# A change to a kernel

A Trainium2 kernel in Tile for eight cores. Each change is traced through the code before it is run; then its result is given, and at the end why.

## The reference

~~~python
import numpy as np
import jax
import jax.numpy as jnp
def _softmax(x, axis=-1):
    return jax.nn.softmax(x, axis=axis)
def _gelu(x):
    return jax.nn.gelu(x, approximate=True)
def _silu(x):
    return jax.nn.silu(x)
def _sigmoid(x):
    return jax.nn.sigmoid(x)
def _layernorm(x, axis=-1, eps=1e-05):
    m = jnp.mean(x, axis=axis, keepdims=True)
    v = jnp.var(x, axis=axis, keepdims=True)
    return (x - m) / jnp.sqrt(v + eps)
def _scatter_add(tgt, idx, src, axis=0):
    return tgt.at[idx].add(src)
def _segment_sum(src, seg, n):
    return jax.ops.segment_sum(src, seg, n)
kernel_name = 'mk_adaln_ffn_d1_seqx_r4_7113fd'
def setup_float32(seed: int=0):
    np.random.seed(seed)
    _w = jnp.asarray
    def _rec_inputs():
        import jax
        import jax.numpy as jnp
        _rk = jax.random.key(0)
        x = -0.000125 + 0.9999 * jax.random.normal(jax.random.fold_in(_rk, 1), (128, 64, 256), jnp.float32)
        _lenS = 64 - jax.random.randint(jax.random.fold_in(_rk, 7), (128,), 0, max(1, 64 // 4) + 1, jnp.int32)
        _lenS2 = 64 - jax.random.randint(jax.random.fold_in(_rk, 8), (128,), 0, max(1, 64 // 4) + 1, jnp.int32)
        cond_1024 = -0.00493535 + 1.00056 * jax.random.normal(jax.random.fold_in(_rk, 11), (128, 256), jnp.float32)
        return (x, cond_1024)
    x, cond_1024 = _rec_inputs()
    def _L0_cond_setup():
        import jax, jax.numpy as jnp
        import numpy as np
        import math
        N, T, D, H = (64, 128, 256, 256)
        key = jax.random.key(0)
        k1, k2, k3, k4 = jax.random.split(key, 4)
        x = jax.random.normal(k1, (N, T, D), dtype=jnp.float32)
        h0 = jax.random.normal(k2, (N, H), dtype=jnp.float32)
        Wx = jax.random.normal(k3, (D, H), dtype=jnp.float32) / math.sqrt(D)
        Wh = jax.random.normal(k4, (H, H), dtype=jnp.float32) / math.sqrt(H)
        b = jnp.zeros((H,), dtype=jnp.float32)
        return {'x': x, 'h0': h0, 'Wx': Wx, 'Wh': Wh, 'b': b}
    _L0_cond_all = _L0_cond_setup()
    _L0_cond_in = {k: v for k, v in _L0_cond_all.items() if k in ('Wx', 'Wh', 'b')}
    del _L0_cond_all
    def _L0_ffn_setup():
        import jax, jax.numpy as jnp
        import numpy as np
        B, S, D, E = (2, 512, 256, 8)
        key = jax.random.key(0)
        ks = jax.random.split(key, 5)
        x = jax.random.normal(ks[0], (B, S, D), dtype=jnp.float32)
        router_w = jax.random.normal(ks[1], (E, D), dtype=jnp.float32) * 0.02
        router_b = jnp.zeros((E,), dtype=jnp.float32)
        expert_w = jax.random.normal(ks[2], (E, D, D), dtype=jnp.float32) * 0.02
        expert_b = jnp.zeros((E, D), dtype=jnp.float32)
        return {'x': x, 'router_w': router_w, 'router_b': router_b, 'expert_w': expert_w, 'expert_b': expert_b}
    _L0_ffn_all = _L0_ffn_setup()
    _L0_ffn_in = {k: v for k, v in _L0_ffn_all.items() if k in ('router_w', 'router_b', 'expert_w', 'expert_b')}
    del _L0_ffn_all
    return {'x': x, 'cond_1024': cond_1024, 'L0_cond_Wx': _L0_cond_in['Wx'], 'L0_cond_Wh': _L0_cond_in['Wh'], 'L0_cond_b': _L0_cond_in['b'], 'L0_ffn_router_w': _L0_ffn_in['router_w'], 'L0_ffn_router_b': _L0_ffn_in['router_b'], 'L0_ffn_expert_w': _L0_ffn_in['expert_w'], 'L0_ffn_expert_b': _L0_ffn_in['expert_b']}
def reference_float32(x, cond_1024, L0_cond_Wx, L0_cond_Wh, L0_cond_b, L0_ffn_router_w, L0_ffn_router_b, L0_ffn_expert_w, L0_ffn_expert_b):
    import jax
    import jax.numpy as jnp
    def _L0_cond_ref(x, h0, Wx, Wh, b):
        import jax, jax.numpy as jnp
        import numpy as np
        import math
        N, T, D, H = (64, 128, 256, 256)
        xW = jnp.einsum('ntd,dh->nth', x, Wx) + b
        def step(prev_h, xw_t):
            next_h = jnp.tanh(prev_h @ Wh + xw_t)
            return (next_h, next_h)
        _, hs = jax.lax.scan(step, h0, jnp.swapaxes(xW, 0, 1))
        return jnp.swapaxes(hs, 0, 1)
    def _L0_ffn_ref(x, router_w, router_b, expert_w, expert_b):
        import jax, jax.numpy as jnp
        import numpy as np
        B, S, D, E = (2, 512, 256, 8)
        logits = jnp.einsum('bsd,ed->bse', x, router_w) + router_b
        probs = jax.nn.softmax(logits, axis=-1)
        weights = jnp.max(probs, axis=-1)
        top1 = jnp.argmax(probs, axis=-1)
        y_all = jnp.einsum('bsd,eod->bseo', x, expert_w) + expert_b
        y = jnp.take_along_axis(y_all, top1[:, :, None, None], axis=2)[:, :, 0, :]
        out = y * weights[:, :, None]
        return out
    x = x + _L0_ffn_ref(_L0_cond_ref(x, cond_1024, L0_cond_Wx, L0_cond_Wh, L0_cond_b), L0_ffn_router_w, L0_ffn_router_b, L0_ffn_expert_w, L0_ffn_expert_b)
    return x
_drawn_inputs = setup_float32
def setup_float32(seed=0):
    import zlib
    import numpy as np
    out = dict(_drawn_inputs(seed))
    spreads = {'L0_cond_b': (0.0, 0.426),
     'L0_ffn_router_b': (0.0, 0.286),
     'L0_ffn_expert_b': (0.0, 0.457)}
    factors = {'cond_1024': 7.126}
    for name, (base, spread) in spreads.items():
        noise = np.random.default_rng([zlib.crc32(name.encode()), seed]).standard_normal(out[name].shape)
        drawn = base * np.exp(spread * noise) if base else spread * noise
        out[name] = jnp.asarray(drawn.astype(out[name].dtype))
    for name, factor in factors.items():
        out[name] = (out[name] * factor).astype(out[name].dtype)
    return out
def setup_inputs():
    return {k: jnp.asarray(v).astype(jnp.bfloat16) for k, v in setup_float32(0).items()}
def reference(**inputs):
    out = reference_float32(**{k: v.astype(jnp.float32) for k, v in inputs.items()})
    return jax.tree.map(lambda v: v.astype(jnp.bfloat16), out)
~~~

## The kernel

This version passes the check below.

~~~python
from contextlib import ExitStack
import concourse.bass as bass
import concourse.tile as tile
from concourse import mybir
from concourse.libnrt import get_dma_mask_from_physical, logical_to_physical_core_id, PhysicalAddress
from concourse.masks import make_identity
BF = mybir.dt.bfloat16
F32 = mybir.dt.float32
U32 = mybir.dt.uint32
AF = mybir.ActivationFunctionType
ALU = mybir.AluOpType
ET = mybir.EngineType
N, T, D, E = 16, 64, 256, 8
TB = 8
HS = 3
NB = T // TB
def input_shard_spec():
    ax = ("core_a", "core_b", "hbm")
    return {"x": (ax, None, None), "cond_1024": (ax, None)}
def kernel(tc, ins, outs):
    nc = tc.nc
    x, h0 = ins["x"], ins["cond_1024"]
    Wx, Wh, bvec = ins["L0_cond_Wx"], ins["L0_cond_Wh"], ins["L0_cond_b"]
    rw, rb = ins["L0_ffn_router_w"], ins["L0_ffn_router_b"]
    ew, eb = ins["L0_ffn_expert_w"], ins["L0_ffn_expert_b"]
    out = outs[0]
    with ExitStack() as st:
        cpool = st.enter_context(tc.sbuf_pool(name="const", bufs=1))
        wpool = st.enter_context(tc.sbuf_pool(name="work", bufs=2))
        mpool = st.enter_context(tc.sbuf_pool(name="mask", bufs=4))
        pacc = st.enter_context(tc.psum_pool(name="pacc", bufs=2))
        pmo = st.enter_context(tc.psum_pool(name="pmo", bufs=2))
        pmk = st.enter_context(tc.psum_pool(name="pmk", bufs=1))
        pms = st.enter_context(tc.psum_pool(name="pms", bufs=1))
        xs = cpool.tile([128, NB, D], BF, name="xs")
        xv = x.rearrange("n (b t) d -> b t n d", t=TB)
        wh = cpool.tile([128, 2, 256], BF, name="wh")
        wx = cpool.tile([128, 2, 256], BF, name="wx")
        h0s = cpool.tile([128, D], BF, name="h0s")
        brow = cpool.tile([128, 256], BF, name="brow")
        rrow = cpool.tile([128, E], BF, name="rrow")
        ebp = cpool.tile([128, D], BF, name="ebp")
        rws = cpool.tile([128, D], BF, name="rws")
        ews = [cpool.tile([128, 2, D], BF, name=f"ews{e}") for e in range(E)]
        ones = cpool.tile([128, 128], BF, name="ones")
        ident = cpool.tile([128, 128], BF, name="ident")
        zer = cpool.tile([128, 512], BF, name="zer")
        iota = cpool.tile([128, E], F32, name="iota")
        iotap = cpool.tile([128, 1], F32, name="iotap")
        iota8 = cpool.tile([128, E, 128], BF, name="iota8")
        bcol = cpool.tile([128, 2], F32, name="bcol")
        warm = cpool.tile([1, 8], F32, name="warm")
        nc.sync.dma_start(out=xs[:, 0, :], in_=xv[0])
        nc.vector.memset(zer[:], 0.0)
        nc.vector.memset(h0s[:], 0.0)
        nc.gpsimd.dma_start(out=h0s[0:N, :], in_=h0[:, :])
        nc.vector.memset(brow[:], 0.0)
        nc.vector.memset(warm[:], 0.0)
        nc.vector.memset(rrow[:], 0.0)
        nc.vector.memset(rws[:], 0.0)
        nc.vector.memset(ones[:], 0.0)
        nc.vector.memset(ones[0:1, :], 1.0)
        nc.vector.memset(ebp[:], 0.0)
        make_identity(nc, ident[:])
        nc.gpsimd.iota(iota[:], pattern=[[1, E]], base=0, channel_multiplier=0,
                       allow_small_or_imprecise_dtypes=True)
        nc.gpsimd.iota(iotap[:], pattern=[[0, 1]], base=0, channel_multiplier=1,
                       allow_small_or_imprecise_dtypes=True)
        nc.gpsimd.iota(iota8[:], pattern=[[1, E], [0, 128]], base=0, channel_multiplier=0,
                       allow_small_or_imprecise_dtypes=True)
        def load_x(eng, b):
            eng.dma_start(out=xs[:, b, :], in_=xv[b])
        nc.sync.dma_start(out=wx[:], in_=Wx.rearrange("(k p) h -> p k h", p=128))
        nc.scalar.dma_start(out=wh[:], in_=Wh.rearrange("(k p) h -> p k h", p=128))
        nc.sync.dma_start(out=brow[0:1, :], in_=bvec.rearrange("(o h) -> o h", o=1))
        def load_e(e):
            nc.sync.dma_start(out=ews[e][:], in_=ew[e].rearrange("(c p) d -> p c d", p=128))
        load_e(0)
        load_e(1)
        load_x(nc.sync, 1)
        for e in range(2, E):
            load_e(e)
        for b in range(2, NB):
            load_x(nc.sync, b)
        nc.gpsimd.dma_start(out=rws[0:E, :], in_=rw[:, :])
        nc.gpsimd.dma_start(out=rrow[0:1, :], in_=rb.rearrange("(o h) -> o h", o=1))
        nc.gpsimd.dma_start(out=ebp[0:E, :], in_=eb[:, :])
        nc.scalar.activation(out=warm[:], in_=warm[:], func=AF.Tanh)
        hT = [cpool.tile([128, 2, 128], BF, name=f"hT{b}") for b in range(NB)]
        h0T = cpool.tile([128, 2, N], BF, name="h0T")
        xTa = cpool.tile([128, 2, HS * N], BF, name="xTa")
        xT = [cpool.tile([128, 2, 128], BF, name=f"xT{b}") for b in range(2)]
        ewT = [cpool.tile([128, 2, D], BF, name=f"ewT{e}") for e in range(E)]
        rwT = cpool.tile([128, 2, E], BF, name="rwT")
        mine = [cpool.tile([128, D], BF, name=f"mine{b}") for b in range(NB)]
        stage = nc.dram_tensor("stage", [8 * N, T, D], BF)
        sv = stage[:, :, :].rearrange("(r n) (b t) d -> b r t n d", n=N, t=TB)
        stage6 = cpool.tile([128, TB, D], BF, name="stage6")
        acc = {}
        S = {}
        def XT(b, k):
            def f():
                if k == 0:
                    S[b, "xp"] = pmk.tile([128, 2, 128], BF, name="mk")
                nc.tensor.transpose(S[b, "xp"][:, k, :], xs[:, b, k * 128:(k + 1) * 128], ident[:])
            return f
        def XC(b, eng):
            def f():
                if eng is nc.scalar:
                    nc.scalar.copy(out=xT[b % 2][:], in_=S[b, "xp"][:])
                else:
                    eng.tensor_copy(xT[b % 2][:], S[b, "xp"][:])
            return f
        def AI(b, m):
            def f():
                a = acc[b, m] = pacc.tile([128, 128], F32, name=f"acc{m}")
                nc.scalar.activation(out=a[:], in_=zer[:, 0:128], func=AF.Identity, bias=bcol[:, m:m + 1])
            return f
        def XP(b, m, k, n=128):
            def f():
                st = b in ("a", 0, 1) and k == 0
                if st:
                    acc[b, m] = pacc.tile([128, 128], F32, name=f"acc{m}")
                src = xTa if b == "a" else xT[b % 2]
                nc.tensor.matmul(acc[b, m][:, 0:n], wx[:, k, m * 128:(m + 1) * 128], src[:, k, 0:n],
                                 start=st, stop=False, skip_group_check=True)
            return f
        def XB(b, m, n=128):
            def f():
                nc.tensor.matmul(acc[b, m][:, 0:n], brow[:, m * 128:(m + 1) * 128], ones[:, 0:n],
                                 start=False, stop=False, skip_group_check=True)
            return f
        def DM(key, n):
            def f():
                if key not in S:
                    S[key] = pmo.tile([128, D], F32, name="mo")
                for _ in range(n):
                    nc.tensor.matmul(S[key][:, 0:128], zer[:, 0:128], zer[:, 0:128], start=True, stop=True,
                                     skip_group_check=True)
            return f
        def BC():
            p = pms.tile([128, 2], F32, name="misc")
            for m in range(2):
                nc.tensor.matmul(p[:, m:m + 1], brow[:, m * 128:(m + 1) * 128], ones[:, 0:1],
                                 start=True, stop=True, skip_group_check=True)
            nc.vector.tensor_copy(bcol[:], p[:])
        def WT(e):
            def f():
                p = pmo.tile([128, 2, 256], BF, name="mo")
                for k in range(2):
                    for c in range(2):
                        nc.tensor.transpose(p[:, k, c * 128:(c + 1) * 128],
                                            ews[e][:, c, k * 128:(k + 1) * 128], ident[:])
                nc.vector.tensor_copy(ewT[e][:], p[:])
            return f
        def WR():
            p = pms.tile([128, 2, 128], BF, name="misc")
            for k in range(2):
                nc.tensor.transpose(p[:, k, :], rws[:, k * 128:(k + 1) * 128], ident[:])
            nc.vector.tensor_copy(rwT[:], p[:, :, 0:E])
        def LG(b):
            def f():
                p = pms.tile([128, E], F32, name="misc")
                for k in range(2):
                    nc.tensor.matmul(p[:], hT[b][:, k, :], rwT[:, k, :], start=(k == 0), stop=False)
                nc.tensor.matmul(p[:], ones[:], rrow[:], start=False, stop=True)
                v8 = wpool.tile([128, 8], F32, name="v8")
                i8 = wpool.tile([128, 8], U32, name="i8")
                ib = wpool.tile([128, 1], BF, name="ib")
                ex = wpool.tile([128, E], F32, name="ex")
                nc.vector.max(out=v8[:], in_=p[:])
                nc.vector.max_index(out=i8[:], in_max=v8[:], in_values=p[:])
                nc.vector.tensor_copy(ib[:], i8[:, 0:1])
                S[b, "ex"], S[b, "ib"] = ex, ib
                if b >= NB - 3:
                    i1 = wpool.tile([128, 1], F32, name="i1")
                    oh = wpool.tile([128, E], F32, name="oh")
                    nc.vector.tensor_copy(i1[:], i8[:, 0:1])
                    nc.vector.tensor_scalar(oh[:], iota[:], i1[:], None, op0=ALU.is_equal)
                    S[b, "oh"] = oh
                nc.vector.tensor_scalar(ex[:], v8[:], v8[:, 0:1], None, op0=ALU.subtract)
            return f
        def EX(b):
            def f():
                ss = wpool.tile([128, 1], F32, name="ss")
                w = wpool.tile([128, 1], F32, name="w")
                ex = S[b, "ex"]
                nc.scalar.activation(out=ex[:], in_=ex[:], func=AF.Exp, accum_out=ss[:])
                nc.vector.reciprocal(w[:], ss[:])
                S[b, "w"] = w
            return f
        def K(b, copy=True):
            def f():
                mk = pms.tile([128, 128], F32, name="misc")
                nc.tensor.matmul(mk[:], S[b, "ib"][:].to_broadcast([128, 128]), ident[:], start=True, stop=True)
                if not copy:
                    S[b, "ix"] = mk
                    return
                ix = S[b, "ix"] = wpool.tile([128, 128], BF, name="ix")
                nc.scalar.copy(out=ix[:], in_=mk[:])
            return f
        def OT(b, eng=nc.vector):
            def f():
                o = wpool.tile([128, 128], BF, name="ohT")
                eng.tensor_scalar(o[:], S[b, "ix"][:], iotap[:], None, op0=ALU.is_equal)
                S[b, "ohT"] = o
            return f
        def EQ(b, lo, hi):
            def f():
                n = hi - lo
                mq = mpool.tile([128, n, 128], BF, name=f"mq{lo}")
                nc.vector.tensor_tensor(out=mq[:], in0=S[b, "ix"][:].unsqueeze(1).to_broadcast([128, n, 128]),
                                        in1=iota8[:, lo:hi, :], op=ALU.is_equal)
                for e in range(lo, hi):
                    S[b, "mq", e] = (mq, e - lo)
            return f
        def MH(b, e, n=2, eng=nc.vector):
            def f():
                mq, i = S[b, "mq", e]
                mh = mpool.tile([128, 2, n, 128], BF, name=f"mh{e}_{n}")
                eng.tensor_tensor(
                    out=mh[:],
                    in0=hT[b][:].unsqueeze(2).to_broadcast([128, 2, n, 128]),
                    in1=mq[:, i:i + n, :].unsqueeze(1).to_broadcast([128, 2, n, 128]), op=ALU.mult)
                for j in range(n):
                    S[b, "mh", e + j] = (mh, j)
            return f
        def MX(b, e):
            def f():
                mh = mpool.tile([128, 2, 1, 128], BF, name=f"mx{e}")
                nc.vector.scalar_tensor_tensor(out=mh[:, :, 0, :],
                                               in0=S[b, "ix"][:].unsqueeze(1).to_broadcast([128, 2, 128]),
                                               scalar=float(e), in1=hT[b][:], op0=ALU.is_equal, op1=ALU.mult)
                S[b, "mh", e] = (mh, 0)
            return f
        def MO(b):
            if (b, "mo") not in S:
                S[b, "mo"] = pmo.tile([128, D], F32, name="mo")
                S[b, "new"] = True
            new, S[b, "new"] = S[b, "new"], False
            return S[b, "mo"], new
        def MB(b, lo, hi):
            def f():
                mo, new = MO(b)
                nc.tensor.matmul(mo[:, lo:hi], S[b, "ohT"][:], ebp[:, lo:hi],
                                 start=new, stop=False, skip_group_check=True)
            return f
        def M(b, i):
            def f():
                e, k = i // 2, i % 2
                mh, j = S[b, "mh", e]
                mo, new = MO(b)
                nc.tensor.matmul(mo[:], mh[:, k, j, :], ewT[e][:, k, :],
                                 start=new, stop=(i == 15), skip_group_check=True)
            return f
        def EP(b):
            def f():
                nc.vector.scalar_tensor_tensor(out=mine[b][:], in0=S[b, "mo"][:], scalar=S[b, "w"][:],
                                               in1=xs[:, b, :], op0=ALU.mult, op1=ALU.add)
            return f
        def Ms(b, lo, hi):
            return [M(b, i) for i in range(lo, hi)] if b >= 0 else []
        def SY(b, e, ks=range(2)):
            def f():
                if ks[0]:
                    pass
                elif e < 2 + 2 * (b == NB - 1) and b >= NB - 2:
                    S[b, "y", e] = pacc.tile([128, D], F32, name=f"acc{e % 2}")
                else:
                    S[b, "y", e] = pmk.tile([128, D], F32, name="mk")
                for k in ks:
                    nc.tensor.matmul(S[b, "y", e][:], hT[b][:, k, :], ewT[e][:, k, :], start=(k == 0), stop=(k == 1))
            return f
        def SZ(b, e):
            def f():
                z = S[b, "z", e] = wpool.tile([128, D], BF, name=f"z{e}")
                nc.scalar.activation(out=z[:], in_=S[b, "y", e][:], func=AF.Copy, scale=S[b, "oh"][:, e:e + 1])
            return f
        def ZS(b, i, j, o, eng=nc.vector):
            def f():
                t = S[b, "z", o] = wpool.tile([128, D], BF, name=f"z{o}")
                eng.tensor_tensor(out=t[:], in0=S[b, "z", i][:], in1=S[b, "z", j][:], op=ALU.add)
            return f
        def ZA(b, i):
            def f():
                A = S[b, "A"] = wpool.tile([128, D], F32, name="A")
                nc.vector.scalar_tensor_tensor(out=A[:], in0=S[b, "z", i][:], scalar=S[b, "w"][:], in1=xs[:, b, :],
                                               op0=ALU.mult, op1=ALU.add)
            return f
        def EA(b):
            def f():
                nc.vector.scalar_tensor_tensor(out=mine[b][:], in0=S[b, "mo"][:], scalar=S[b, "w"][:],
                                               in1=S[b, "A"][:], op0=ALU.mult, op1=ALU.add)
            return f
        M6 = [8, 9, 10, 11, 12, 13, 14, 15, 6, 7]
        def sched(b):
            s = [[] for _ in range(TB)]
            p, pp = b - 1, b - 2
            if b == 0:
                s[0] += [XT(0, 0), XT(0, 1), XC(0, nc.vector)]
                s[1] += [BC, WT(0)]
                s[2] += [XP(0, m, k) for m in range(2) for k in range(2)] + [XB(0, m) for m in range(2)]
                s[3] += [XT(1, 0), WT(1)]
                s[4] += [XT(1, 1), XC(1, nc.scalar), WT(2)]
                s[5] += [WT(3), XP(1, 0, 0), XP(1, 0, 1)]
                s[6] += [WR, WT(4), XP(1, 1, 0)]
                s[7] += [XP(1, 1, 1), XB(1, 0), XB(1, 1), WT(5)]
                return s
            if b == NB - 1:
                m6 = iter([M(p, i) for i in M6[:8]])
                nx = lambda n: [next(m6) for _ in range(n)]
                s[0] += [LG(p)] + Ms(pp, 10, 12)
                s[1] += Ms(pp, 12, 15)
                s[2] += [SY(p, 0, [0]), K(p), SY(p, 0, [1]), EQ(p, 4, 6), MH(p, 4), EQ(p, 6, 8), EQ(p, 3, 4), MH(p, 6),
                         MH(p, 3, 1), OT(p, nc.gpsimd)]
                s[3] += [SY(p, 1), SZ(p, 0)] + Ms(pp, 15, 16)
                s[4] += [SY(p, 2), SZ(p, 1), ZS(p, 0, 1, 4, nc.gpsimd), MB(pp, 0, 256), EA(pp)]
                s[5] += [SZ(p, 2)] + nx(3)
                s[6] += nx(3) + [ZS(p, 2, 4, 5), EX(p)]
                s[7] += nx(2)
                return s
            s[0] += [LG(p), AI(b + 1, 0)] + Ms(pp, 8, 10)
            s[1] += [XT(b + 1, 0), XT(b + 1, 1), XC(b + 1, nc.scalar)] + Ms(pp, 10, 12)
            s[2] += [K(p)] + Ms(pp, 12, 14)
            if b < NB - 2:
                s[2] += [EQ(p, 0, 2), MH(p, 0), EQ(p, 2, 4), MH(p, 2)]
            else:
                s[2] += [EQ(p, 1, 4), MH(p, 1, 1), MH(p, 2)]
            s[2] += [EQ(p, 4, 8), MH(p, 4), MH(p, 6, eng=nc.gpsimd), OT(p, nc.gpsimd)]
            s[3] += [XP(b + 1, 0, 0), XP(b + 1, 0, 1), AI(b + 1, 1)] + Ms(pp, 14, 16)
            s[4] += [EX(p)]
            if b == 1:
                for e in range(6, E):
                    s[e - 6] += [WT(e)]
                s[3] += [DM((0, "mo"), 3)]
                s[4] += [DM((0, "mo"), 2)]
                S[0, "new"] = True
            if pp >= 0:
                s[4] += [MB(pp, 0, 256), EP(pp)]
            if b == NB - 2:
                s[4] += [SY(p, 0, [0])]
            s[4] += [XP(b + 1, 1, 0), XP(b + 1, 1, 1)]
            if b < NB - 2:
                s[5] += Ms(p, 0, 3)
                s[6] += Ms(p, 3, 6)
                s[7] += Ms(p, 6, 8)
            else:
                s[5] += [SY(p, 0, [1])] + Ms(p, 2, 4)
                s[6] += Ms(p, 4, 7) + [SZ(p, 0)]
                s[7] += Ms(p, 7, 10) + [ZA(p, 0)]
            return s
        ov = out.rearrange("(r n) (b t) d -> b t n r d", n=N, t=TB)
        def send(b):
            rows = lambda ranks: slice(ranks[0] * N, (ranks[-1] + 1) * N)
            cols = slice(b * TB, (b + 1) * TB)
            groups = [(b, range(1, 8), 1)] if b != NB - 2 else [(NB, range(6, 8), 1), (b, range(1, 6), TB)]
            for arm in tc.SwitchCoreId(engines=[ET.Pool, ET.SP], n=128):
                rank = arm.logical % 8
                base = arm.logical - rank
                phys = lambda r: logical_to_physical_core_id(base + r, arm.node_id_4)
                if rank == 0:
                    cc.wait_entry_barrier(synchronizes=[])
                    nc.sync.dma_start(out=ov[b, :, :, 0, :], in_=mine[b][:])
                    for sem, ranks, n in groups:
                        tot = n * sum(get_dma_mask_from_physical(phys(r), arm.pa.phys).bit_count() for r in ranks)
                        src = stage[rows(ranks), cols, :] if n == 1 else stage6[rows(ranks)]
                        cc.wait_inc(cc.sems[sem], tot, acquire=[src])
                        nc.sync.dma_start(out=out[rows(ranks), cols, :], in_=src)
                else:
                    dst = phys(0)
                    mask = get_dma_mask_from_physical(arm.pa.phys, dst)
                    tgt = PhysicalAddress.from_phys(dst, node_id=arm.node_id_4)
                    sem, _, n = next(g for g in groups if rank in g[1])
                    if n == 1:
                        pieces = [(sv[b, rank], mine[b][:])]
                    else:
                        pieces = [(stage6[rank * N:(rank + 1) * N, t], mine[b][t * N:(t + 1) * N, :])
                                  for t in range(TB)]
                    for d, m in pieces:
                        cc.remote_dma(d, m, remote_sem=cc.sems[sem],
                                      pid=tgt.pnc, routing_id=tgt.rid, dma_engine_mask=mask)
        with tc.collective(replica_groups=[list(range(8))], shared_outs=[stage[:, :, :], stage6[:]], sems=NB + 1) as cc:
            with tc.manual_schedule(engines={ET.PE, ET.Activation, ET.DVE}):
                d = S["d"] = pmo.tile([128, 512], F32, name="mo")
                for _ in range(6):
                    nc.tensor.matmul(d[:], zer[:, 0:128], zer[:], start=True, stop=True)
                DM("d", 2)()
                p = pmk.tile([128, 2, HS * N], F32, name="mk")
                for k in range(2):
                    nc.tensor.matmul(p[:, k, :], xs[:, 0, k * 128:(k + 1) * 128], ident[:, 0:HS * N],
                                     start=True, stop=True, skip_group_check=True)
                nc.vector.tensor_copy(xTa[:], p[:])
                p = pms.tile([128, 2, N], F32, name="misc")
                for k in range(2):
                    nc.tensor.matmul(p[:, k, :], h0s[:, k * 128:(k + 1) * 128], ident[:, 0:N],
                                     start=True, stop=True, skip_group_check=True)
                nc.vector.tensor_copy(h0T[:], p[:])
                DM("d", 2)()
                for m in range(2):
                    for k in range(2):
                        XP("a", m, k, HS * N)()
                for m in range(2):
                    XB("a", m, HS * N)()
                for b in range(NB):
                    side = sched(b)
                    for t in range(TB):
                        if t == 0:
                            src = (lambda k: h0T[:, k, :]) if b == 0 else (lambda k: hT[b - 1][:, k, 112:128])
                        else:
                            src = lambda k: hT[b][:, k, (t - 1) * N:t * N]
                        sl = slice(t * N, (t + 1) * N)
                        ac = [acc["a" if b == 0 and t < HS else b, m] for m in range(2)]
                        for m in range(2):
                            for k in range(2):
                                nc.tensor.matmul(ac[m][:, sl], wh[:, k, m * 128:(m + 1) * 128], src(k),
                                                 start=False, stop=False, skip_group_check=True)
                            nc.scalar.activation(out=hT[b][:, m, sl], in_=ac[m][:, sl], func=AF.Tanh)
                        for f in side[t]:
                            f()
                    if b >= 2:
                        send(b - 2)
                b = NB - 1
                def ZI(b, e):
                    def f():
                        mo, new = MO(b)
                        nc.tensor.matmul(mo[:], ident[:], S[b, "z", e][:], start=new, stop=False,
                                         skip_group_check=True)
                    return f
                tail = [LG(b), SY(b, 0)] + [M(b - 1, i) for i in M6[8:]] + [MB(b - 1, 0, 256), ZI(b - 1, 5)]
                tail += [K(b, copy=False), MX(b, 5), EP(b - 1), lambda: send(b - 1), MX(b, 6), MX(b, 7), OT(b)]
                tail += [SZ(b, 0)]
                for e in range(1, 5):
                    tail += [SY(b, e), SZ(b, e)]
                tail += [ZS(b, 2, 3, 5), EX(b)] + Ms(b, 10, 12) + [ZI(b, 0), ZI(b, 1)] + Ms(b, 12, 16)
                tail += [MB(b, 0, 256), ZI(b, 5), ZI(b, 4), EP(b)]
                for f in tail:
                    f()
                send(b)
~~~

## The check

Each version is built for the chip and then run in the instruction-level simulator with its race detector on. The run must end, and the outputs must be finite and agree with the reference within bounds. A version can fail by a data race, a semaphore race, a deadlock, NaN or inf, wrong values, a read of memory that it has not written, or a refusal by the build. The simulator fills memory that was never written with NaN and refuses most reads of bytes that still belong to an earlier tile. Tile gives a tile its slot at its first write; tiles of one tag take their slots in the order in which the code first writes them, while other ready work may be reordered; a deadlock over slots is found when the kernel is built. The race detector takes semaphore waits and drains, with what follows from them, as order. Queue order serves between TensorE's matmuls and transposes, except in the row-tile case below; on another engine it does not order a compute instruction's write after an earlier compute instruction's read, whatever the distance. It also counts as data races, when nothing orders them, two engines on one PSUM bank and 32-partition quadrant, reads included; two matmuls from different row tiles of one tiling mode into one bank and quadrant; and two Pool instructions in which different Q7 cores both read or both write the same 16 partitions, the cores being counted from each operand's start partition. A wait on an engine's compute instruction covers its earlier compute instructions. Most reads of SBUF or PSUM bytes last written under another tensor's name are refused, padding included.

## Change 1, to the kernel above

~~~diff
--- before.py
+++ after.py
@@ -14,6 +14,7 @@
 TB = 8
 HS = 3
 NB = T // TB
+NS = [0] * (NB - 4) + [1, 2, 4, 4]
 def input_shard_spec():
     ax = ("core_a", "core_b", "hbm")
     return {"x": (ax, None, None), "cond_1024": (ax, None)}
@@ -45,7 +46,7 @@
         ones = cpool.tile([128, 128], BF, name="ones")
         ident = cpool.tile([128, 128], BF, name="ident")
         zer = cpool.tile([128, 512], BF, name="zer")
-        iota = cpool.tile([128, E], F32, name="iota")
+        iotau = cpool.tile([128, E], U32, name="iotau")
         iotap = cpool.tile([128, 1], F32, name="iotap")
         iota8 = cpool.tile([128, E, 128], BF, name="iota8")
         bcol = cpool.tile([128, 2], F32, name="bcol")
@@ -62,8 +63,7 @@
         nc.vector.memset(ones[0:1, :], 1.0)
         nc.vector.memset(ebp[:], 0.0)
         make_identity(nc, ident[:])
-        nc.gpsimd.iota(iota[:], pattern=[[1, E]], base=0, channel_multiplier=0,
-                       allow_small_or_imprecise_dtypes=True)
+        nc.gpsimd.iota(iotau[:], pattern=[[1, E]], base=0, channel_multiplier=0)
         nc.gpsimd.iota(iotap[:], pattern=[[0, 1]], base=0, channel_multiplier=1,
                        allow_small_or_imprecise_dtypes=True)
         nc.gpsimd.iota(iota8[:], pattern=[[1, E], [0, 128]], base=0, channel_multiplier=0,
@@ -170,15 +170,14 @@
                 ex = wpool.tile([128, E], F32, name="ex")
                 nc.vector.max(out=v8[:], in_=p[:])
                 nc.vector.max_index(out=i8[:], in_max=v8[:], in_values=p[:])
+                nc.vector.tensor_scalar(ex[:], v8[:], v8[:, 0:1], None, op0=ALU.subtract)
                 nc.vector.tensor_copy(ib[:], i8[:, 0:1])
                 S[b, "ex"], S[b, "ib"] = ex, ib
-                if b >= NB - 3:
-                    i1 = wpool.tile([128, 1], F32, name="i1")
+                if NS[b]:
                     oh = wpool.tile([128, E], F32, name="oh")
-                    nc.vector.tensor_copy(i1[:], i8[:, 0:1])
-                    nc.vector.tensor_scalar(oh[:], iota[:], i1[:], None, op0=ALU.is_equal)
+                    nc.vector.tensor_tensor(out=oh[:], in0=iotau[:], in1=i8[:, 0:1].to_broadcast([128, E]),
+                                            op=ALU.is_equal)
                     S[b, "oh"] = oh
-                nc.vector.tensor_scalar(ex[:], v8[:], v8[:, 0:1], None, op0=ALU.subtract)
             return f
         def EX(b):
             def f():
@@ -260,14 +259,11 @@
             return f
         def Ms(b, lo, hi):
             return [M(b, i) for i in range(lo, hi)] if b >= 0 else []
-        def SY(b, e, ks=range(2)):
-            def f():
-                if ks[0]:
-                    pass
-                elif e < 2 + 2 * (b == NB - 1) and b >= NB - 2:
-                    S[b, "y", e] = pacc.tile([128, D], F32, name=f"acc{e % 2}")
-                else:
-                    S[b, "y", e] = pmk.tile([128, D], F32, name="mk")
+        def SY(b, e, bank, ks=(0, 1)):
+            def f():
+                if ks[0] == 0:
+                    S[b, "y", e] = (pacc.tile([128, D], F32, name=bank) if bank[:3] == "acc" else
+                                    (pmk if bank == "mk" else pmo).tile([128, D], F32, name=bank))
                 for k in ks:
                     nc.tensor.matmul(S[b, "y", e][:], hT[b][:, k, :], ewT[e][:, k, :], start=(k == 0), stop=(k == 1))
             return f
@@ -292,7 +288,6 @@
                 nc.vector.scalar_tensor_tensor(out=mine[b][:], in0=S[b, "mo"][:], scalar=S[b, "w"][:],
                                                in1=S[b, "A"][:], op0=ALU.mult, op1=ALU.add)
             return f
-        M6 = [8, 9, 10, 11, 12, 13, 14, 15, 6, 7]
         def sched(b):
             s = [[] for _ in range(TB)]
             p, pp = b - 1, b - 2
@@ -307,53 +302,61 @@
                 s[7] += [XP(1, 1, 1), XB(1, 0), XB(1, 1), WT(5)]
                 return s
             if b == NB - 1:
-                m6 = iter([M(p, i) for i in M6[:8]])
-                nx = lambda n: [next(m6) for _ in range(n)]
-                s[0] += [LG(p)] + Ms(pp, 10, 12)
-                s[1] += Ms(pp, 12, 15)
-                s[2] += [SY(p, 0, [0]), K(p), SY(p, 0, [1]), EQ(p, 4, 6), MH(p, 4), EQ(p, 6, 8), EQ(p, 3, 4), MH(p, 6),
-                         MH(p, 3, 1), OT(p, nc.gpsimd)]
-                s[3] += [SY(p, 1), SZ(p, 0)] + Ms(pp, 15, 16)
-                s[4] += [SY(p, 2), SZ(p, 1), ZS(p, 0, 1, 4, nc.gpsimd), MB(pp, 0, 256), EA(pp)]
-                s[5] += [SZ(p, 2)] + nx(3)
-                s[6] += nx(3) + [ZS(p, 2, 4, 5), EX(p)]
-                s[7] += nx(2)
+                s[0] += [LG(p), M(pp, 13), M(pp, 14)]
+                s[1] += [M(pp, 15), MB(pp, 0, 256), EA(pp), SY(p, 0, "acc0", [0])]
+                s[2] += [K(p), SY(p, 0, "acc0", [1]), SY(p, 1, "acc1", [0])]
+                s[2] += [EQ(p, 4, 6), MH(p, 4), EQ(p, 6, 8), MH(p, 6), OT(p, nc.gpsimd)]
+                s[3] += [EX(p), SY(p, 1, "acc1", [1]), SY(p, 2, "mk"), SZ(p, 0)]
+                s[4] += [SY(p, 3, "mo"), SZ(p, 1), ZS(p, 0, 1, 4, nc.gpsimd)]
+                s[5] += Ms(p, 8, 11) + [SZ(p, 2)]
+                s[6] += [M(p, 11), MB(p, 0, 256), M(p, 12), SZ(p, 3), ZS(p, 2, 3, 5), ZS(p, 4, 5, 6), ZA(p, 6)]
+                s[7] += Ms(p, 13, 16)
                 return s
-            s[0] += [LG(p), AI(b + 1, 0)] + Ms(pp, 8, 10)
-            s[1] += [XT(b + 1, 0), XT(b + 1, 1), XC(b + 1, nc.scalar)] + Ms(pp, 10, 12)
-            s[2] += [K(p)] + Ms(pp, 12, 14)
-            if b < NB - 2:
-                s[2] += [EQ(p, 0, 2), MH(p, 0), EQ(p, 2, 4), MH(p, 2)]
-            else:
-                s[2] += [EQ(p, 1, 4), MH(p, 1, 1), MH(p, 2)]
-            s[2] += [EQ(p, 4, 8), MH(p, 4), MH(p, 6, eng=nc.gpsimd), OT(p, nc.gpsimd)]
-            s[3] += [XP(b + 1, 0, 0), XP(b + 1, 0, 1), AI(b + 1, 1)] + Ms(pp, 14, 16)
-            s[4] += [EX(p)]
+            L = iter([M(pp, i) for i in range(2 * NS[pp] + 9, 16)] + [MB(pp, 0, 256)] if pp >= 0 else [])
+            nx = lambda n: [f for f, _ in zip(L, range(n))]
+            s[0] += [LG(p), AI(b + 1, 0)] + nx(2)
+            s[1] += [XT(b + 1, 0), XT(b + 1, 1), XC(b + 1, nc.scalar)] + nx(2)
+            s[2] += [K(p)] + nx(2)
             if b == 1:
                 for e in range(6, E):
                     s[e - 6] += [WT(e)]
                 s[3] += [DM((0, "mo"), 3)]
                 s[4] += [DM((0, "mo"), 2)]
                 S[0, "new"] = True
-            if pp >= 0:
-                s[4] += [MB(pp, 0, 256), EP(pp)]
-            if b == NB - 2:
-                s[4] += [SY(p, 0, [0])]
+            n = NS[p]
+            if pp >= 0 and n == 2:
+                s[2] += [EA(pp)]
+            if n == 0:
+                s[2] += [EQ(p, 0, 2), MH(p, 0), EQ(p, 2, 4), MH(p, 2)]
+            elif n == 1:
+                s[2] += [EQ(p, 1, 4), MH(p, 1, 1), MH(p, 2)]
+            else:
+                s[2] += [EQ(p, 2, 4), MH(p, 2)]
+            s[2] += [EQ(p, 4, 8), MH(p, 4), MH(p, 6, eng=nc.gpsimd), OT(p, nc.gpsimd)]
+            s[3] += [XP(b + 1, 0, 0), XP(b + 1, 0, 1), AI(b + 1, 1)]
+            s[4] += [EX(p)]
+            if n < 2:
+                s[3] += nx(2)
+                if pp >= 0:
+                    s[4] += [EP(pp)]
+                if n:
+                    s[4] += [SY(p, 0, "mk")]
+                    s[6] += [SZ(p, 0), ZA(p, 0)]
+            else:
+                s[3] += [SY(p, 0, "mk")]
+                s[4] += [SY(p, 1, "mo")]
+                s[5] += [SZ(p, 0)]
+                s[6] += [SZ(p, 1), ZS(p, 0, 1, 2, nc.gpsimd)]
+                s[7] += [ZA(p, 2)]
             s[4] += [XP(b + 1, 1, 0), XP(b + 1, 1, 1)]
-            if b < NB - 2:
-                s[5] += Ms(p, 0, 3)
-                s[6] += Ms(p, 3, 6)
-                s[7] += Ms(p, 6, 8)
-            else:
-                s[5] += [SY(p, 0, [1])] + Ms(p, 2, 4)
-                s[6] += Ms(p, 4, 7) + [SZ(p, 0)]
-                s[7] += Ms(p, 7, 10) + [ZA(p, 0)]
+            for i in range(3):
+                s[5 + i] = Ms(p, 2 * n + 3 * i, 2 * n + 3 * i + 3) + s[5 + i]
             return s
         ov = out.rearrange("(r n) (b t) d -> b t n r d", n=N, t=TB)
         def send(b):
             rows = lambda ranks: slice(ranks[0] * N, (ranks[-1] + 1) * N)
             cols = slice(b * TB, (b + 1) * TB)
-            groups = [(b, range(1, 8), 1)] if b != NB - 2 else [(NB, range(6, 8), 1), (b, range(1, 6), TB)]
+            groups = [(b, range(1, 8), 1)]
             for arm in tc.SwitchCoreId(engines=[ET.Pool, ET.SP], n=128):
                 rank = arm.logical % 8
                 base = arm.logical - rank
@@ -426,13 +429,12 @@
                         nc.tensor.matmul(mo[:], ident[:], S[b, "z", e][:], start=new, stop=False,
                                          skip_group_check=True)
                     return f
-                tail = [LG(b), SY(b, 0)] + [M(b - 1, i) for i in M6[8:]] + [MB(b - 1, 0, 256), ZI(b - 1, 5)]
-                tail += [K(b, copy=False), MX(b, 5), EP(b - 1), lambda: send(b - 1), MX(b, 6), MX(b, 7), OT(b)]
-                tail += [SZ(b, 0)]
-                for e in range(1, 5):
-                    tail += [SY(b, e), SZ(b, e)]
-                tail += [ZS(b, 2, 3, 5), EX(b)] + Ms(b, 10, 12) + [ZI(b, 0), ZI(b, 1)] + Ms(b, 12, 16)
-                tail += [MB(b, 0, 256), ZI(b, 5), ZI(b, 4), EP(b)]
+                tail = [LG(b), EA(b - 1), lambda: send(b - 1), EX(b), SY(b, 0, "acc0"), SY(b, 1, "acc1"),
+                        SY(b, 2, "acc0", [0]), K(b, copy=False)]
+                tail += [MX(b, e) for e in range(4, E)] + [OT(b)]
+                tail += [SZ(b, 0), SZ(b, 1), SY(b, 2, "acc0", [1]), SZ(b, 2), SY(b, 3, "acc1"), SZ(b, 3)]
+                tail += [ZS(b, 0, 1, 4, nc.gpsimd)] + Ms(b, 8, 14) + [ZI(b, 4)] + Ms(b, 14, 16)
+                tail += [ZI(b, 2), ZI(b, 3), MB(b, 0, 256), EP(b)]
                 for f in tail:
                     f()
                 send(b)
~~~

### Trace

**Step 1. Hunks in order.**
- `NS = [0,0,0,0,1,2,4,4]`: experts of each block that go through `SY`/`SZ` instead of masks.
- `iota` F32 becomes `iotau` U32.
- `LG`: `ex` moves up; `i1` goes; `oh` compares `iotau` with broadcast `i8[:, 0:1]`.
- `SY` takes an explicit bank: `acc0`, `acc1`, `mk` or `mo`.
- `M6` goes.
- `sched`, last block: new order, four experts through `SY`, tags `z0`..`z6`.
- `sched`, other blocks: the remaining `M` and `MB` come from an iterator `L` through `nx`; `EA`/`EP` move.
- `send`: one group for every block; `stage6` and semaphore `NB` lose their use.
- tail: four experts through `SY`, four `MX`, one Pool `ZS`.

**Step 2. `oh` and `iotau`.** Who writes `iotau` before `LG` reads it? `nc.gpsimd.iota(iotau[:], pattern=[[1, E]], ...)` writes 0..7 in all partitions, an operation the Trainium skill's GPSIMD page assigns to that engine. `i8` is written by `max_index`. Both inputs are SBUF from partition 0, and integers below 8 are exact in fp32. The output is F32 0/1, which `SZ` takes as a `[P,1]` scale. `oh` exists for blocks 4..7, exactly where `SZ` is called. Legal and right.

**Step 3. Bank slots for `SY`.** `acc0` has two slots. Its late order is acc[6,0], acc[7,0], y(6,0), y(7,0), y(7,2). y(6,0) in block 7, step 1, takes the slot of acc[6,0], whose last tanh ended in block 6. y(7,0) takes that of y(6,0), free since `SZ(6,0)` at step 3 of block 7; y(7,2) takes that of acc[7,0], free after t=7. `acc1` runs alike. `mk` (one slot): y(4,0) is written in block 5 step 4 and read by `SZ` at step 6, before `XT(7)` in block 6 step 1. y(5,0) comes at step 3 after `XC`; y(6,2) follows in block 7. `mo` (two slots): mo3, mo4, y(5,1), mo5, y(6,3), mo6, mo7. y(5,1) at block 6 step 4 needs `EP(3)`, done in block 5; mo5 at step 5 needs `EA(4)`, issued at step 2; y(6,3) needs `SZ(5,1)`, block 6 step 6; mo6 needs `EA(5)`, block 7 step 1. No first write waits on a later instruction.

**Step 4. `start` on the acc banks.** Could `start=(k == 0)` in `SY` clear bits that a recurrence accumulator needs? y(6,0) sits in the bank of acc[6,0] while acc[7,0] has the other slot, and no `AI` comes after block 6. No open group is touched.

**Step 5. The iterator, run by hand.** The lines are:

`L = iter([M(pp, i) for i in range(2 * NS[pp] + 9, 16)] + [MB(pp, 0, 256)] if pp >= 0 else [])`
`nx = lambda n: [f for f, _ in zip(L, range(n))]`

Does `nx(2)` take two items? Python's `zip` asks its first argument first. After two pairs it calls `next(L)` a third time, obtains an item, then finds `range(2)` exhausted and drops that item. So each `nx(2)` with enough left consumes three and returns two.

Block 2 (p=1, pp=0): `L` holds M9, M10, M11, M12, M13, M14, M15, MB.
- `s[0]`: M9, M10 are issued; M11 is dropped.
- `s[1]`: M12, M13 are issued; M14 is dropped.
- `s[2]`: M15, MB are issued; `L` is then empty.
- `s[3]` (n=0): nothing.

The earlier block's `Ms(p, 0, 3)`, `(3, 6)`, `(6, 9)` issued M0..M8, so M11 and M14 of block 0 are issued nowhere. M11 is expert 5, k=1; M14 is expert 7, k=0.

Blocks 3, 4 and 5 have NS[pp]=0, eight items and the same three calls: M11 and M14 of blocks 1, 2 and 3 are also lost.

Block 6 (pp=4, NS=1): `L` holds M11, M12, M13, M14, M15, MB.
- `s[0]`: M11, M12; M13 is dropped.
- `s[1]`: M14, M15; MB is dropped.
- `s[2]`: nothing.

Block 4 therefore lacks expert 6, k=1, and the whole expert bias.

**Step 6. Does anything restore them?** `EP(pp)` at step 4 and `EA(pp)` at step 2 read `S[b, "mo"]` as it stands; no other line issues those `M`. The accumulator was started by the first `M` (`start=new`), so every column is written and finite. The loss raises no condition: `skip_group_check=True` is set, M15 with `stop` still comes, and the unused mask and `ohT` tiles are merely unread.

**Step 7. Size of the error.** A token of expert 5 or 7 in blocks 0..3 loses half of its 256-term product. With `expert_w` at 0.02 and hidden values near ±1, y is about 0.3, the lost half about 0.2. The weight is the greatest of eight probabilities, perhaps 0.25, so the output is off by about 0.05 rms. In block 4 every token loses `expert_b`, spread 0.457, hence about 0.11 rms, with maxima of several tenths. The FFN term itself is of that size, so this is far above bf16 rounding. The exact bounds are not printed.

**Step 8. Blocks 5, 6 and 7.** Block 5: `Ms(p, 4 + 3*i, ...)` gives M4..M12, block 7 gives M13..M15 and MB, and z2 = z0+z1 enters through `ZA`. Block 6: M8..M15, MB, and z6 the sum of four experts. Block 7: M8..M15, z4, z2, z3, MB. All complete. `w`, `A`, `oh`, `ohT` and the z tags have two slots, each reused, if at all, two blocks later, after its readers.

**Step 9. `send` and Pool.** `send(6)` is now like the other sends, semaphore 6 with seven senders. The tail's Pool `ZS(b, 0, 1, 4, ...)` may stand behind rank 0's wait, but the other ranks' sends depend on nothing there beyond entry, so it delays without a cycle. `stage6` remains in `shared_outs` with no other access; how the builder treats that is not printed.

**Step 10. Weighing.** The dropped matmuls are certain on every schedule and core: ten instructions of blocks 0..4 are never emitted, and the results stay finite. No race, slot cycle or unwritten read was found ahead of it. What remains is a loose bound or an objection to the idle `stage6`. The forecast is wrong values.

Verdict before the run: it gives wrong values (chance of passing: 5 in 100).

### Result

The version gave wrong values.

~~~text
AssertionError: relative error 3.738763e-02 > 2e-2
assert 0.037387626392987046 < 0.02
~~~

## Trying a fix

Step 5 of the trace found it: `zip(L, range(n))` takes a third item from `L` at each `nx(2)` and drops it. The missing `M` of blocks 0 to 4, with block 4's `MB`, account for the relative error 3.738763e-02 against 2e-2. The counter must be asked first.

~~~diff
--- before.py
+++ after.py
@@ -314,5 +314,5 @@
                 return s
             L = iter([M(pp, i) for i in range(2 * NS[pp] + 9, 16)] + [MB(pp, 0, 256)] if pp >= 0 else [])
-            nx = lambda n: [f for f, _ in zip(L, range(n))]
+            nx = lambda n: [f for _, f in zip(range(n), L)]
             s[0] += [LG(p), AI(b + 1, 0)] + nx(2)
             s[1] += [XT(b + 1, 0), XT(b + 1, 1), XC(b + 1, nc.scalar)] + nx(2)
~~~

With `range(n)` asked first, `nx(2)` takes exactly two. Blocks 2 to 5 hold eight items for four calls; block 6 holds six for three, so `MB` precedes `EP` or `EA` everywhere. The ten restored matmuls read masks and `ohT` tiles already written, and the last read of each `mo` still comes before its slot's next first write. What is left is a hidden second numerical fault or a race in the longer TensorE order; both look unlikely. Chance of passing: 92 in 100.

The patched version passed the check.

The run confirms that the dropped closures alone made the values wrong; the patched version was not run on a chip. The patch cures the fault, since every `M` and `MB` is now issued, and gives up no part of the change. No other `zip` is printed. One correction: "at each `nx(2)`" is false, because the third call of blocks 2 to 6, and the fourth of blocks 2 to 5, drop nothing.

## Why change 1 failed

The deciding rule is Python's `zip` order, seen in the code; no skill page is needed. `zip` polls its arguments left to right, so an iterator that others share must come after the one that counts.

Before the change nothing was shared in this way: fixed ranges such as `Ms(pp, 8, 10)` named each matmul, and the last block's `nx` called `next(m6)` exactly `n` times. A chip would be harmed too, since the matmuls are absent from the program itself (not run).

The trace in hindsight. The forecast was right, and step 5 decided it: its lists and its lost closures recount correctly, nine `M` and one `MB`.

Step 9 is false in "may stand behind rank 0's wait": `cc.wait_inc` as called here executes nothing and holds no engine; rank 0's later read of `stage` waits for the count.

Step 6 is false in "the unused mask and `ohT` tiles are merely unread": only block 4's `ohT` goes unread. The mask tiles are still read, for instance `mh6_2` by M12 when M13 is lost.

Step 7's magnitudes were estimates made without the bound, which the message gives. The patched version settles the idle `stage6` doubt, and also the slot orders of step 3 as far as the checker goes.

To carry over. When a schedule is dealt out from one shared iterator through `zip`, list what each call consumes as well as what it returns, and check that every accumulation step and the bias is issued once for each block.
